# Tensor-engine waits on the two rotating PSUM banks of an attention and layer-norm kernel, merged into one wait per bank

A Trainium2 kernel in raw Bass, reviewed for correctness before it was run.

## The reference

~~~python
import numpy as np
import jax
import jax.numpy as jnp
def _softmax(x, axis=-1):
    return jax.nn.softmax(x, axis=axis)
def _gelu(x):
    return jax.nn.gelu(x, approximate=True)
def _silu(x):
    return jax.nn.silu(x)
def _sigmoid(x):
    return jax.nn.sigmoid(x)
def _layernorm(x, axis=-1, eps=1e-5):
    m = jnp.mean(x, axis=axis, keepdims=True)
    v = jnp.var(x, axis=axis, keepdims=True)
    return (x - m) / jnp.sqrt(v + eps)
def _scatter_add(tgt, idx, src, axis=0):
    return tgt.at[idx].add(src)
def _segment_sum(src, seg, n):
    return jax.ops.segment_sum(src, seg, n)
kernel_name = 'mk_conv_seq_d1_conv_nhwc512_0f6552'
def setup_inputs(seed: int = 0):
    np.random.seed(seed)
    _w = jnp.asarray
    def _rec_inputs():
        import jax
        import jax.numpy as jnp
        _gk = jax.random.key(seed)
        x = -0.0001748 + 1 * jax.random.normal(jax.random.fold_in(_gk, 1), (16, 30, 30, 512), jnp.float32)
        return x
    x = _rec_inputs()
    def _L0_conv_setup():
        import jax, jax.numpy as jnp
        import numpy as np
        D_MODEL = 512
        NUM_HEADS = 8
        BIAS_SIZE = 2 * 30 - 1
        LN_EPS = 1e-05
        def _spatial_bias_matrix(spatial_bias, H, W):
            idx = jnp.arange(H * W)
            hh, ww = (idx // W, idx % W)
            dist = jnp.abs(hh[:, None] - hh[None, :]) + jnp.abs(ww[:, None] - ww[None, :])
            return spatial_bias[:, 0][dist]
        key = jax.random.key(seed)
        ks = jax.random.split(key, 12)
        d = D_MODEL
        s = 1.0 / np.sqrt(d)
        inp = {'x': jax.random.normal(ks[0], (16, 30, 30, d), dtype=jnp.float32), 'wq': jax.random.normal(ks[1], (d, d), dtype=jnp.float32) * s, 'bq': jnp.zeros((d,), jnp.float32), 'wk': jax.random.normal(ks[2], (d, d), dtype=jnp.float32) * s, 'bk': jnp.zeros((d,), jnp.float32), 'wv': jax.random.normal(ks[3], (d, d), dtype=jnp.float32) * s, 'bv': jnp.zeros((d,), jnp.float32), 'wo': jax.random.normal(ks[4], (d, d), dtype=jnp.float32) * s, 'bo': jnp.zeros((d,), jnp.float32), 'ln_gamma': jnp.ones((d,), jnp.float32), 'ln_beta': jnp.zeros((d,), jnp.float32), 'spatial_bias': jax.random.normal(ks[5], (BIAS_SIZE, BIAS_SIZE), dtype=jnp.float32) * 0.02}
        return inp
    _L0_conv_all = _L0_conv_setup()
    _L0_conv_in = {k: v for k, v in _L0_conv_all.items() if k in ('wq', 'bq', 'wk', 'bk', 'wv', 'bv', 'wo', 'bo', 'ln_gamma', 'ln_beta', 'spatial_bias', )}
    del _L0_conv_all
    return {
        "x": x,
        "L0_conv_wq": _L0_conv_in["wq"],
        "L0_conv_bq": _L0_conv_in["bq"],
        "L0_conv_wk": _L0_conv_in["wk"],
        "L0_conv_bk": _L0_conv_in["bk"],
        "L0_conv_wv": _L0_conv_in["wv"],
        "L0_conv_bv": _L0_conv_in["bv"],
        "L0_conv_wo": _L0_conv_in["wo"],
        "L0_conv_bo": _L0_conv_in["bo"],
        "L0_conv_ln_gamma": _L0_conv_in["ln_gamma"],
        "L0_conv_ln_beta": _L0_conv_in["ln_beta"],
        "L0_conv_spatial_bias": _L0_conv_in["spatial_bias"],
    }
def reference(x, L0_conv_wq, L0_conv_bq, L0_conv_wk, L0_conv_bk, L0_conv_wv, L0_conv_bv, L0_conv_wo, L0_conv_bo, L0_conv_ln_gamma, L0_conv_ln_beta, L0_conv_spatial_bias):
    import jax
    import jax.numpy as jnp
    def _L0_conv_ref(x, wq, bq, wk, bk, wv, bv, wo, bo, ln_gamma, ln_beta, spatial_bias):
        import jax, jax.numpy as jnp
        import numpy as np
        D_MODEL = 512
        NUM_HEADS = 8
        BIAS_SIZE = 2 * 30 - 1
        LN_EPS = 1e-05
        def _spatial_bias_matrix(spatial_bias, H, W):
            idx = jnp.arange(H * W)
            hh, ww = (idx // W, idx % W)
            dist = jnp.abs(hh[:, None] - hh[None, :]) + jnp.abs(ww[:, None] - ww[None, :])
            return spatial_bias[:, 0][dist]
        B, H, W, d_model = x.shape
        S = H * W
        d_k = d_model // NUM_HEADS
        x_seq = x.reshape(B, S, d_model)
        def proj(w, b):
            return (x_seq @ w + b).reshape(B, S, NUM_HEADS, d_k).transpose(0, 2, 1, 3)
        q = proj(wq, bq)
        k = proj(wk, bk)
        v = proj(wv, bv)
        scores = jnp.einsum('bhqd,bhkd->bhqk', q, k) / jnp.sqrt(jnp.float32(d_k))
        scores = scores + _spatial_bias_matrix(spatial_bias, H, W)[None, None]
        attn = jax.nn.softmax(scores, axis=-1)
        ctx = jnp.einsum('bhqk,bhkd->bhqd', attn, v)
        ctx = ctx.transpose(0, 2, 1, 3).reshape(B, S, d_model)
        out = ctx @ wo + bo
        resid = out + x_seq
        mu = jnp.mean(resid, axis=-1, keepdims=True)
        var = jnp.mean((resid - mu) ** 2, axis=-1, keepdims=True)
        out = (resid - mu) * jax.lax.rsqrt(var + LN_EPS) * ln_gamma + ln_beta
        return out.reshape(B, H, W, d_model)
    def _gn(v, G=32, eps=1e-5):
        B_, H_, W_, C_ = v.shape
        g = v.reshape(B_, H_, W_, G, C_ // G)
        m = jnp.mean(g, axis=(1, 2, 4), keepdims=True)
        s = jnp.var(g, axis=(1, 2, 4), keepdims=True)
        return ((g - m) / jnp.sqrt(s + eps)).reshape(v.shape)
    def _ln_c(v, eps=1e-6):
        m = jnp.mean(v, axis=-1, keepdims=True)
        s = jnp.var(v, axis=-1, keepdims=True)
        return (v - m) / jnp.sqrt(s + eps)
    def _ln_t(v, eps=1e-5):
        m = jnp.mean(v, axis=-1, keepdims=True)
        s = jnp.var(v, axis=-1, keepdims=True)
        return (v - m) / jnp.sqrt(s + eps)
    def _to_tokens(v):
        B_, H_, W_, C_ = v.shape
        return v.reshape(B_, H_ * W_, C_)
    def _from_tokens(t, like):
        return t.reshape(like.shape)
    x = _L0_conv_ref(x, L0_conv_wq, L0_conv_bq, L0_conv_wk, L0_conv_bk, L0_conv_wv, L0_conv_bv, L0_conv_wo, L0_conv_bo, L0_conv_ln_gamma, L0_conv_ln_beta, L0_conv_spatial_bias)
    return x
_drawn_inputs = setup_inputs
def setup_inputs(seed=0):
    import zlib
    import numpy as np
    out = dict(_drawn_inputs(seed))
    spreads = {'L0_conv_bq': (0.0, 0.8),
     'L0_conv_bk': (0.0, 2.0),
     'L0_conv_bv': (0.0, 0.1),
     'L0_conv_bo': (0.0, 0.1),
     'L0_conv_ln_gamma': (1.0, 0.2),
     'L0_conv_ln_beta': (0.0, 0.1)}
    factors = {'L0_conv_spatial_bias': 39.002}
    for name, (base, spread) in spreads.items():
        noise = np.random.default_rng([zlib.crc32(name.encode()), seed]).standard_normal(out[name].shape)
        drawn = base * np.exp(spread * noise) if base else spread * noise
        out[name] = jnp.asarray(drawn.astype(out[name].dtype))
    for name, factor in factors.items():
        out[name] = (out[name] * factor).astype(out[name].dtype)
    return out
~~~

## The kernel before

This version passed the check below.

Parts that the change does not touch are left out, as marked.

~~~python
from contextlib import ExitStack
import concourse.bass as bass
from concourse import mybir
F32 = mybir.dt.float32
F32R = mybir.dt.float32r
ALU = mybir.AluOpType
ACT = mybir.ActivationFunctionType
B, GRID, D, HEADS = 16, 30, 512, 8
S = GRID * GRID
DK = D // HEADS
TT = 120
NT = -(-S // TT)
LAST = S - (NT - 1) * TT
HALF = S // 2
QUAD = 32
BLOCKS = -(-HALF // QUAD)
SK = BLOCKS * QUAD
KT = D // 128
PAIRS = HEADS // 2
PER_PAIR = GRID // 2
UNITS = PAIRS * PER_PAIR
PER_GROUP = 4
PAIR_GROUPS = -(-PER_PAIR // PER_GROUP)
GROUPS = PAIRS * PAIR_GROUPS
BIAS = 2 * GRID - 1
WIN = HALF // GRID + 2 * (PER_PAIR - 1)
EPS = 1e-5
BIG = 3.0e38
CLAMP = 80.0
PARTS = 3
TERMS = [(0, 0), (0, 1), (1, 0)]
KEY, QUERY = 0, 1
PIECES = [(KEY, 0), (KEY, 1), (QUERY, 0), (QUERY, 1)]
AHEAD = 6
RING = 6
STATS = 3
SLOTS = 4
END = UNITS + 10
PV_UNITS = [4, 8, 12, 16, 20, 24, 28, 30, 34, 38, 42, 46, 50, 54, 58, 60]
XT_UNITS = [30, 30, 32, 32, 34, 34, 36, 36]
SPLIT_UNITS = [0, 0, 4, 7, 8, 11, 14, 16]
FINAL_UNITS = [54, 54, 58, 58, 62, 62, 64, 64]
def group_at(u):
    return {at: g for g, at in enumerate(PV_UNITS)}.get(u)
def pieces(p, js=range(4)):
    return [("piece", p, j) for j in js]
def value(t):
    return ("value", t)
def out(t):
    return ("out", t)
EARLY = [("piece", 1, 2), out(0), ("piece", 1, 3), out(1), out(2), out(3), ("piece", 2, 0), out(4), ("piece", 2, 1),
         out(5), ("piece", 2, 2), out(6), ("piece", 2, 3), out(7)] + pieces(3)
LATE = [value(0), value(1), ("piece", 4, 0), value(2), ("piece", 4, 1), value(3), ("piece", 4, 2), value(4),
        ("piece", 4, 3), value(5), value(6), value(7), ("piece", 5, 0), ("piece", 5, 1)]
PV_STEPS, FULL_STEPS = 2, 8
def place(items, u):
    at, ends, room = {}, {}, 0
    for item in items:
        k = 0
        while k < KT:
            if not room:
                cap = PV_STEPS if u in PV_UNITS or u == 0 else FULL_STEPS
                u, room, used = u + 2, cap, 0
            n = min(room, KT - k)
            at.setdefault(u - 2, []).append((item, k, k + n))
            k, room, used = k + n, room - n, used + n
        e = u - 2
        ends[item] = min(e + (1 if cap == FULL_STEPS and used <= KT else 2), UNITS - 1)
    return at, ends
STEPS, EVICT = place(EARLY, 0)
LATE_STEPS, LATE_EVICT = place(LATE, XT_UNITS[-1])
STEPS = {u: STEPS.get(u, []) + LATE_STEPS.get(u, []) for u in set(STEPS) | set(LATE_STEPS)}
EVICT.update(LATE_EVICT)
SEQUENCE = EARLY + [("xt", t) for t in range(NT)] + LATE
BANK = {item: n % 2 for n, item in enumerate(SEQUENCE)}
PROLOGUE = [("first_xt", t) for t in range(NT)] + pieces(4) + [value(t) for t in range(NT)] + pieces(5, (0, 1)) + [("bv_wo", 0)]
PROLOGUE_STEPS = {-6: [value(0), value(1), value(2)], -4: [value(3), value(4), value(5)],
                  -2: [value(6), value(7)] + pieces(5, (0, 1)) + [("bv_wo", 0)]}
def bank_of(item):
    if item[0] in ("first_xt", "final"):
        return item[1] % 2
# ... lines 82 to 84 left out
def wanted(item, first, last):
    if item[0] == "out":
        return not first
    if item[0] in ("xt", "value") or item[0] == "piece" and item[1] >= PAIRS:
        return not last
    return True
def background(u, first, last):
    work = [("xt", t, 0, KT) for t in range(NT) if XT_UNITS[t] == u and not last]
    work += [(*item, k0, k1) for item, k0, k1 in STEPS.get(u, []) if wanted(item, first, last)]
    if last:
# ... lines 95 to 98 left out
def evicted(u, first, last):
    items = [("xt", t) for t in range(NT) if XT_UNITS[t] + 1 == u and not last]
    items += [item for item in SEQUENCE if EVICT.get(item) == u and wanted(item, first, last)]
    if last:
        items += [("final", t) for t in range(NT) if FINAL_UNITS[t] + 1 == u]
# ... lines 104 to 106 left out
def in_bank(items, bank):
    return [w for w in items if bank_of(w) == bank]
BANKS = 2
COUNTS = [[len(in_bank(PROLOGUE, bank)), len(in_bank(order(True, False), bank)),
           len(in_bank(order(False, False), bank))] for bank in range(BANKS)]
class Image:
    xt = "xt"
    def __init__(self, b, first=False, last=False):
        self.b, self.first, self.last = b, first, last
        self.units = END if last else UNITS
        self.order = order(first, last)
    def start(self, bank):
        before, in_first, in_middle = COUNTS[bank]
        return before + (0 if self.first else (self.b - 1) * in_middle + in_first)
    def use(self, item):
        bank = bank_of(item)
        return self.start(bank) + in_bank(self.order, bank).index(item)
    def unit(self, u):
        return self.b * UNITS + u
    def pair(self, p):
        return self.b * PAIRS + p
    def group(self, g):
        return self.b * GROUPS + g
    def live(self, u):
        return not (self.first and u < 0) and not (self.last and u >= UNITS)
    def background(self, u):
        return background(u, self.first, self.last)
    def evicted(self, u):
        return evicted(u, self.first, self.last) if u >= 0 else []
    def out_tiles(self, u):
        return out_tiles(u, self.first, self.last) if u >= 0 else []
class Prologue:
    b, first, last = -1, True, False
    xt = "first_xt"
    def use(self, item):
        return in_bank(PROLOGUE, bank_of(item)).index(item)
    def pair(self, p):
        return p - PAIRS
def images(eng, body):
    im = Image(0, first=True)
# ... lines 147 to 154 left out
def known(n, least=0):
    return isinstance(n, int) and n <= least
def rows(t):
    return LAST if t == NT - 1 else TT
def value_rows(t):
    half, j = divmod(t, NT // 2)
# ... lines 161 to 163 left out
def attention_layernorm(nc, x, wq, bq, wk, bk, wv, bv, wo, bo, gamma, beta, spatial_bias, out):
    x_t = x.rearrange("b h w d -> b (h w) d")
    out_t = out.rearrange("b h w d -> b (h w) d")
    with ExitStack() as ctx:
        def sb(name, shape, dt=F32):
            return ctx.enter_context(nc.sbuf_tensor(name, shape, dt))
        def sem(name):
            return ctx.enter_context(nc.semaphore(name))
        def dram(name, shape, dt):
            return nc.dram_tensor(name, shape, dt, kind="Internal").ap()
        w_split = dram("w_split", [PAIRS, 128, 2, 2, KT, 128], F32)
        v_dram = dram("v_dram", [2, SK, D], F32)
        bias_grid = dram("bias_grid", [BIAS + 2, BIAS], F32)
# ... lines 177 to 181 left out
        with nc.sbuf_tensor("last_tokens", [TT, NT, D], F32) as last_tokens:
            pass
        xt = sb("xt", [128, 2, KT, S], F32R)
        values = sb("values", [128, 2, BLOCKS, 128])
        stage = sb("stage", [TT, 2, D])
# ... lines 187 to 189 left out
        prob_t = sb("prob_t", [128, 2, PER_GROUP, 2, SK])
        ctx_sb = sb("ctx_sb", [128, PAIRS, S])
        ctx_split = sb("ctx_split", [128, 2, 2, PAIRS, TT], F32R)
        tokens = sb("tokens", [TT, SLOTS, D])
        x_nat = y = tokens
        bo_all = sb("bo_all", [TT, D])
        gamma_all = sb("gamma_all", [TT, D])
        beta_all = sb("beta_all", [TT, D])
        bq_col = sb("bq_col", [128, PAIRS])
        bk_col = sb("bk_col", [128, PAIRS])
        bv_col = sb("bv_col", [128, PAIRS])
        ident = sb("ident", [128, 128])
        own = sb("own", [128, STATS, 2, 4])
# ... lines 203 to 225 left out
        s_ps = ctx.enter_context(nc.psum_tensor("s_ps", [128, 2, 2, 512], F32))
        pv_ps = ctx.enter_context(nc.psum_tensor("pv_ps", [128, 2, 512], F32))
        r_ps = ctx.enter_context(nc.psum_tensor("r_ps", [128, BANKS, 512], F32))
# ... lines 229 to 263 left out
        ctx_kept = sem("ctx_kept")
        bank_full = [sem(f"bank_full{i}") for i in range(BANKS)]
        bank_free = [sem(f"bank_free{i}") for i in range(BANKS)]
        xt_hi_done = sem("xt_hi_done")
        first_x_in = [sem(f"first_x_in{t}") for t in range(NT)]
# ... lines 269 to 286 left out
        block = ctx.enter_context(nc.Block())
        pro = Prologue()
        def first_x(t):
            if t < SLOTS:
# ... lines 291 to 293 left out
        def y_of(t, final):
            return last_tokens[0:rows(t), t, :] if final else y[0:rows(t), t % SLOTS, :]
        def out_no(im, work):
            return NT * (im.b if work[0] == "final" else im.b - 1) + work[1]
        def columns(half):
            return slice(half * HALF, (half + 1) * HALF)
        @block.sync
        def _(sp):
# ... lines 302 to 314 left out
            def keep_split(kind, src, kept, split):
                sp.wait_ge(w_lo, split)
                for part in range(2):
                    for p in range(PAIRS):
                        sp.dma_start(w_split[p, :, kind, part, :, :], src[:, part, :, 128 * p:128 * p + 128].bitcast(F32)
                                     ).then_inc(kept, 16)
            keep_split(KEY, wk_split, wk_kept, 3)
            sp.wait_ge(grid_kept, 16)
            windows = bass.AP(tensor=bias_grid.tensor, offset=bias_grid.offset + GRID - 1,
# ... lines 324 to 338 left out
            def keep_value(im, t):
# ... lines 340 to 342 left out
                if not isinstance(im, Prologue):
                    for i in range(2):
                        sp.wait_ge(v_in[i], 64 * PAIRS // 2 * (im.b + 1))
                        sp.nop(nofuse=True)
                sp.dma_start(v_dram[half, j:j + n, :], stage[0:n, t % 2, :]).then_inc(v_kept[t % 2], 16)
# ... lines 348 to 356 left out
                sp.dma_start(x_nat[0:rows(t), t % SLOTS, :], x_t[b, t * TT:t * TT + rows(t), :]
                             ).then_inc(x_in[t % SLOTS], 16)
            def load_residual(b, t):
                sp.dma_start(y[0:rows(t), t % SLOTS, :], x_t[b, t * TT:t * TT + rows(t), :]
                             ).then_inc(res_in[t % SLOTS], 16)
            def store(im, work):
                t, final = work[1], work[0] == "final"
                b = B - 1 if final else im.b - 1
                sp.wait_ge(shifted, out_no(im, work) + 1)
                sp.nop(nofuse=True)
                sp.dma_start(out_t[b, t * TT:t * TT + rows(t), :], y_of(t, final)).then_inc(stored[t % SLOTS], 16)
            def body(im, u):
                if u % 2 and im.live(u + 5):
                    exchange(im, u + 5)
                if u < 0:
                    for work in PROLOGUE_STEPS.get(u - 1, []):
                        if work[0] == "value":
                            keep_value(pro, work[1])
                    return
                for work in im.evicted(u - 1):
                    if work[0] == "value":
                        keep_value(im, work[1])
                for work in im.out_tiles(u - 4):
                    store(im, work)
                for work in im.out_tiles(u - 5):
                    if work[0] == "out" and work[1] + SLOTS < NT:
                        t = work[1]
                        sp.wait_ge(stored[t % SLOTS], 16 * (NT // SLOTS * (im.b - 1) + t // SLOTS + 1))
                        sp.nop(nofuse=True)
                        load_residual(im.b - 1, t + SLOTS)
                if not im.last:
                    if u == XT_UNITS[0] - 2:
                        for t in range(SLOTS):
                            if im.first:
                                use = ("first_xt", t)
                                sp.wait_ge(bank_full[bank_of(use)], pro.use(use) + 1)
                            else:
                                sp.wait_ge(stored[t], 16 * NT // SLOTS * im.b)
                                sp.nop(nofuse=True)
                            load_x(im.b + 1, t)
                    for t in range(SLOTS):
                        if u == XT_UNITS[t] + 1:
                            use = ("xt", t)
                            sp.wait_ge(bank_full[bank_of(use)], im.use(use) + 1)
                            sp.nop(nofuse=True)
                            load_x(im.b + 1, t + SLOTS)
                    if u == XT_UNITS[-1] + 2:
                        for t in range(SLOTS):
                            use = ("xt", t + SLOTS)
                            sp.wait_ge(bank_full[bank_of(use)], im.use(use) + 1)
                            sp.nop(nofuse=True)
                            load_residual(im.b, t)
                elif u == XT_UNITS[0]:
                    for use in pieces(PAIRS - 1):
                        sp.wait_ge(bank_full[bank_of(use)], im.use(use) + 1)
                    for t in range(NT):
                        sp.dma_start(y_of(t, True), x_t[B - 1, t * TT:t * TT + rows(t), :]).then_inc(last_in[t], 16)
            images(sp, body)
            for i in range(SLOTS):
                sp.wait_ge(stored[i], 16 * (NT // SLOTS) * B)
        @block.tensor
        def _(pe):
            def bank_wait(im, use):
                bank, n = bank_of(use), im.use(use)
                if not known(n):
                    pe.wait_ge(bank_free[bank], n)
            def xt_tile(im, t):
                use = (im.xt, t)
                bank = bank_of(use)
                bank_wait(im, use)
                if isinstance(im, Prologue):
                    tile = first_x(t)
                    pe.wait_ge(first_x_in[t], 16)
                else:
                    tile = x_nat[:, t % SLOTS, :]
                    pe.wait_ge(x_in[t % SLOTS], 16 * (NT // SLOTS * im.b + t // SLOTS + 1))
                n = rows(t) if isinstance(im, Prologue) else TT
                for k in range(KT):
                    last = pe.transpose(r_ps[:, bank, k * TT:k * TT + n], tile[0:n, 128 * k:128 * k + 128], ident[0:n, 0:n])
                last.then_inc(bank_full[bank], 1)
            def piece(im, p, j, k0, k1):
                kind, half = PIECES[j]
                use = ("piece", p, j)
                bank, pair = bank_of(use), im.pair(p)
                if k0 == 0:
                    bank_wait(im, use)
                    if p == PAIRS and j == 0:
                        for t in range(NT):
                            xt_use = (im.xt, t)
                            pe.wait_ge(bank_free[bank_of(xt_use)], im.use(xt_use) + 1)
                    if half == 0:
                        if known(pair):
                            pe.wait_ge(w_lo, kind + 1)
                        else:
                            pe.wait_ge(w_in[kind], 16 * pair)
                for k in range(k0, k1):
                    for i, (a, c) in enumerate(TERMS):
                        last = pe.matmul(r_ps[:, bank, 0:HALF], w_sb[:, kind, a, k, :], xt[:, c, k, columns(half)],
                                         start=(k == 0 and i == 0), stop=(k == KT - 1 and i == PARTS - 1))
                if k1 == KT:
                    last.then_inc(bank_full[bank], 1)
            def value_tile(im, t, k0, k1):
                bank = bank_of(("value", t))
                half, j, n = value_rows(t)
                at = HALF * half + j
                if k0 == 0:
                    bank_wait(im, ("value", t))
                    if t < 2:
                        if isinstance(im, Prologue):
                            pe.wait_ge(w_lo, 5)
                        else:
                            for tt in range(NT):
                                xt_use = (im.xt, tt)
                                pe.wait_ge(bank_free[bank_of(xt_use)], im.use(xt_use) + 1)
                for k in range(k0, k1):
                    for i, (a, c) in enumerate(TERMS):
                        last = pe.matmul(r_ps[0:n, bank, :], xt[:, a, k, at:at + n], wv_sb[:, c, k, :],
                                         start=(k == 0 and i == 0), stop=(k == KT - 1 and i == PARTS - 1))
                if k1 == KT:
                    last.then_inc(bank_full[bank], 1)
            def bv_through_wo(im):
                use = ("bv_wo", 0)
                bank = bank_of(use)
                bank_wait(im, use)
                pe.wait_ge(bv_widened, KT)
                pe.wait_ge(wo_raw, 16)
                for k in range(KT):
                    last = pe.matmul(r_ps[0:TT, bank, :], bv_wide[:, k, :], raw_wo[:, k, :], start=(k == 0), stop=(k == KT - 1))
                last.then_inc(bank_full[bank], 1)
            def out_tile(im, work, k0, k1):
                t = work[1]
                bank = bank_of(work)
                if k0 == 0:
                    bank_wait(im, work)
                    pe.wait_ge(split_lo, out_no(im, work) + 1)
                for k in range(k0, k1):
                    for i, (a, c) in enumerate(TERMS):
                        last = pe.matmul(r_ps[0:TT, bank, :], ctx_split[:, t % 2, a, k, :], wo_sb[:, c, k, :],
                                         start=(k == 0 and i == 0), stop=(k == PAIRS - 1 and i == PARTS - 1))
                if k1 == KT:
                    last.then_inc(bank_full[bank], 1)
            def work_on(im, work, k0=0, k1=KT):
                if work[0] in ("xt", "first_xt"):
                    xt_tile(im, work[1])
                elif work[0] == "piece":
                    piece(im, work[1], work[2], k0, k1)
                elif work[0] == "value":
                    value_tile(im, work[1], k0, k1)
                elif work[0] == "bv_wo":
                    bv_through_wo(im)
                else:
                    out_tile(im, work, k0, k1)
            def scores(im, u):
                p, v = divmod(u, PER_PAIR)
                unit = im.unit(u)
                if v == 0:
                    of = pro if im.first and u == 0 else im
                    for j in range(len(PIECES)):
                        if p == 1 and PIECES[j][0] == KEY:
                            use, n = ("piece", PAIRS + 1, j), im.start(bank_of(("piece", PAIRS + 1, j)))
                        else:
                            use = ("piece", PAIRS if of is pro else p, j)
                            n = of.use(use) + 1
                        pe.wait_ge(bank_free[bank_of(use)], n)
                if not known(unit, 1):
                    pe.wait_ge(scores_min, 2 * (unit - 1))
                pe.nop(nofuse=True)
                for a in range(2):
                    q0 = GRID * (2 * v + a)
                    for r in range(2):
                        row = 2 * QUAD * a + QUAD * r
                        for head in range(2):
                            d = slice(DK * head, DK * head + DK)
                            last = pe.matmul(s_ps[row:row + QUAD, u % 2, head, 0:HALF], q_sb[d, p % 2, q0:q0 + QUAD],
                                             k_sb[d, p % 2, columns(r)], start=True, stop=True, skip_group_check=True)
                last.then_inc(scores_full, 1)
            def context(im, g):
                p, gi = divmod(g, PAIR_GROUPS)
                n, group = group_units(g), im.group(g)
                pe.wait_ge(turned, im.unit(PER_PAIR * p + PER_GROUP * gi + n))
                if gi == 0:
                    pe.wait_ge(v_in[p % 2], 64 * (PAIRS // 2 * im.b + p // 2 + 1))
                if not known(group):
                    pe.wait_ge(ctx_kept, group)
                pe.nop(nofuse=True)
                for j in range(BLOCKS):
                    for a in range(2):
                        half = slice(2 * QUAD * a, 2 * QUAD * a + 2 * QUAD)
                        for head in range(2):
                            d = slice(DK * head, DK * head + DK)
                            last = pe.matmul(pv_ps[d, a, 0:n * GRID].rearrange("d (u w) -> d u w", u=n),
                                             values[half, p % 2, j, d],
                                             prob_t[half, g % 2, 0:n, head, QUAD * j:QUAD * j + GRID],
                                             start=(j == 0), stop=(j == BLOCKS - 1), skip_group_check=True)
                last.then_inc(pv_full, 1)
            pe.wait_ge(ident_ok, 1)
            for t in range(NT):
                work_on(pro, ("first_xt", t))
            for work in pieces(4):
                work_on(pro, work)
            pe.wait_ge(cleared, 3)
            def body(im, u):
                if u % 2 == 0:
                    for x in (u + AHEAD, u + AHEAD + 1):
                        if im.live(x):
                            scores(im, x)
                if u < 0:
                    for work in PROLOGUE_STEPS.get(u, []):
                        work_on(pro, work)
                    return
                if u == 0 and not im.first:
                    context(Before(im), GROUPS - 1)
                g = group_at(u)
                if g is not None:
                    context(im, g)
                for work in im.background(u):
                    work_on(im, work[:-2], *work[-2:])
            images(pe, body)
        @block.scalar
        def _(act):
            def weight_hi(dst, src, scale=1.0):
                nc.scalar.activation(dst, src, ACT.Copy, scale=scale).then_inc(w_hi, 1)
            def xt_hi(im, t):
                m, bank = rows(t), bank_of((im.xt, t))
                act.wait_ge(bank_full[bank], im.use((im.xt, t)) + 1)
                nc.scalar.activation(xt[:, 0, :, t * TT:t * TT + m],
                                     r_ps[:, bank, 0:KT * TT].rearrange("p (k t) -> p k t", k=KT)[:, :, 0:m],
                                     ACT.Copy).then_inc(xt_hi_done, 1)
            def keep_piece(im, p, j):
                kind, half = PIECES[j]
                use = ("piece", p, j)
                bank, pair = bank_of(use), im.pair(p)
                if not known(pair, 1):
                    act.wait_ge(scores_full, PER_PAIR * (pair - 1))
                act.wait_ge(bank_full[bank], im.use(use) + 1)
                dst, bias = (q_sb, bq_col) if kind == QUERY else (k_sb, bk_col)
                nc.scalar.activation(dst[:, p % 2, columns(half)], r_ps[:, bank, 0:HALF], ACT.Identity,
                                     bias=bias[:, p % PAIRS:p % PAIRS + 1]).then_inc(bank_free[bank], 1)
                if half and not (im.last and p == PAIRS - 1):
                    if im is pro:
                        act.wait_ge((wk_kept, wq_kept)[kind], 16 * 2 * PAIRS)
                    act.dma_start(w_sb[:, kind, :, :, :].bitcast(F32), w_split[(p + 1) % PAIRS, :, kind]
                                  ).then_inc(w_in[kind], 16)
            def stage_value(im, t):
                use = ("value", t)
                bank = bank_of(use)
                half, j, n = value_rows(t)
                if im is pro and t < 2:
                    act.wait_ge(v_padded, 32)
                else:
                    act.wait_ge(v_kept[t % 2], 16 * (NT // 2 * (im.b + 1) + t // 2))
                act.wait_ge(bank_full[bank], im.use(use) + 1)
                nc.scalar.activation(stage[0:n, t % 2, :], r_ps[0:n, bank, :], ACT.Copy).then_inc(bank_free[bank], 1)
                act.wait_ge(bank_free[bank], im.use(use) + 1)
                act.nop(nofuse=True).then_inc(v_staged, 1)
            def load_values(im, p):
# ... lines 613 to 637 left out
            def keep_context(im, g):
                p, gi = divmod(g, PAIR_GROUPS)
                n, q0 = group_units(g), gi * PER_GROUP * 2 * GRID
                act.wait_ge(pv_full, im.group(g) + 1)
                if p == 0 and not im.first:
                    act.wait_ge(split_lo, NT * (im.b - 1) + 2 * gi + 2)
                nc.scalar.activation(
                    ctx_sb[:, p, q0:q0 + n * 2 * GRID].rearrange("d (u a w) -> d u a w", u=n, a=2),
                    pv_ps[:, :, 0:n * GRID].rearrange("d a (u w) -> d u a w", u=n), ACT.Copy).then_inc(ctx_kept, 1)
            act.wait_ge(wk_raw, 16)
            weight_hi(w_sb[:, KEY, 0, :, :], raw_wk[:, :, 0:128])
            act.wait_ge(wq_raw, 16)
            weight_hi(w_sb[:, QUERY, 0, :, :], raw_wq[:, :, 0:128], -float(DK) ** -0.5)
            for t in range(NT):
                xt_hi(pro, t)
            weight_hi(wk_split[:, 0], raw_wk)
            weight_hi(wq_split[:, 0], raw_wq, -float(DK) ** -0.5)
            act.wait_ge(columns_in, 48)
            act.wait_ge(bq_scaled, 1)
            for j in range(len(PIECES)):
                keep_piece(pro, 4, j)
            act.wait_ge(wv_raw, 16)
            act.wait_ge(wk_kept, 16 * 2 * PAIRS)
            weight_hi(wv_sb[:, 0, :, :], raw_wv)
            def body(im, u):
                if im.live(u + AHEAD):
                    exponentials(im, u + AHEAD)
                if u % 2 and im.live(u + 3):
                    ratios(im, u + 3)
                if u < 0:
                    for work in PROLOGUE_STEPS.get(u - 1, []):
                        if work[0] == "value":
                            stage_value(pro, work[1])
                        elif work[0] == "piece":
                            keep_piece(pro, *work[1:])
                    if u == -3:
                        act.wait_ge(wo_raw, 16)
                        act.wait_ge(wq_kept, 16 * 2 * PAIRS)
                        weight_hi(wo_sb[:, 0, :, :], raw_wo)
                    return
                for at, p in ((0, 0), (3, 1), (18, 2), (32, 3)):
                    if u == at:
                        load_values(im, p)
                if u == 1 and not im.first:
                    keep_context(Before(im), GROUPS - 1)
                g = group_at(u - 1)
                if g is not None:
                    keep_context(im, g)
                for work in im.evicted(u):
                    if work[0] == "xt":
                        xt_hi(im, work[1])
                    elif work[0] == "piece":
                        keep_piece(im, *work[1:])
                    elif work[0] == "value":
# ... lines 692 to 694 left out
        def _(dve):
# ... lines 696 to 711 left out
            nc.vector.memset(q_sb[:, :, S:S + 2], 0.0).then_inc(cleared, 1)
            weight_lo(1, w_sb[:, KEY, 1, :, :], w_sb[:, KEY, 0, :, :], raw_wk[:, :, 0:128], 1.0)
            weight_lo(2, w_sb[:, QUERY, 1, :, :], w_sb[:, QUERY, 0, :, :], raw_wq[:, :, 0:128], -float(DK) ** -0.5)
            dve.wait_ge(columns_in, 48)
            nc.vector.tensor_scalar(bq_col[:, :], bq_col[:, :], -float(DK) ** -0.5, None, ALU.mult
                                    ).then_inc(bq_scaled, 1)
            def xt_lo(im, t):
                use = (im.xt, t)
                m, bank = rows(t), bank_of(use)
                dve.wait_ge(xt_hi_done, NT * (im.b + 1) + t + 1)
                nc.vector.tensor_tensor(xt[:, 1, :, t * TT:t * TT + m],
                                        r_ps[:, bank, 0:KT * TT].rearrange("p (k t) -> p k t", k=KT)[:, :, 0:m],
                                        xt[:, 0, :, t * TT:t * TT + m].bitcast(F32), ALU.subtract
                                        ).then_inc(bank_free[bank], 1)
            def biased_scores(im, u):
                unit, v = im.unit(u), u % PER_PAIR
# ... lines 728 to 742 left out
            def turn(im, u):
# ... lines 744 to 746 left out
                dve.wait_ge(prob_done, 2 * im.unit(u) + 2)
                if v % PER_GROUP == 0 and not known(group, 1):
                    dve.wait_ge(pv_full, group - 1)
                nc.vector.transpose(out=prob_t[:, g % 2, v % PER_GROUP, :, :].rearrange("p h k -> p (h k)"),
                                    in_=prob[:, u % RING, :, :].rearrange("p h k -> p (h k)")).then_inc(turned, 1)
            def out_sum(im, work):
                t, final = work[1], work[0] == "final"
                y = y_of(t, final)
                i, m, n = t % SLOTS, rows(t), out_no(im, work) + 1
                bank, use = bank_of(work), im.use(work)
                dve.wait_ge(bank_full[bank], use + 1)
                dve.wait_ge(res_bias, n)
                nc.vector.tensor_tensor(y, r_ps[0:m, bank, :], y, ALU.add).then_inc(bank_free[bank], 1)
                dve.wait_ge(bank_free[bank], use + 1)
                nc.vector.bn_stats(stats[0:m, i, :], y).then_inc(stats_done, 1)
                dve.wait_ge(stats_done, n)
# ... lines 763 to 771 left out
            for t in range(NT):
                xt_lo(pro, t)
            weight_lo(3, wk_split[:, 1], wk_split[:, 0], raw_wk, 1.0)
            weight_lo(4, wq_split[:, 1], wq_split[:, 0], raw_wq, -float(DK) ** -0.5)
# ... lines 776 to 784 left out
            def body(im, u):
                if im.live(u):
                    turn(im, u)
                if u % 2 == 0 and im.live(u + 2):
                    weights(im, u + 2)
                if im.live(u + AHEAD):
                    biased_scores(im, u + AHEAD)
                if u < 0:
                    if u == -3:
                        weight_lo(6, wo_sb[:, 1, :, :], wo_sb[:, 0, :, :], raw_wo, 1.0)
                    if u == -1:
                        dve.wait_ge(small_in, 16 * 3)
                        use = ("bv_wo", 0)
                        bank = bank_of(use)
                        dve.wait_ge(bank_full[bank], pro.use(use) + 1)
                        nc.vector.tensor_tensor(bo_all[:, :], r_ps[0:TT, bank, :], bo_all[:, :], ALU.add
                                                ).then_inc(bank_free[bank], 1)
                        dve.wait_ge(bank_free[bank], pro.use(use) + 1)
                        dve.wait_ge(w_lo, 6)
                    return
                for work in im.evicted(u):
                    if work[0] == "xt":
                        xt_lo(im, work[1])
                    elif work[0] in ("out", "final"):
# ... lines 809 to 813 left out
        def _(pool):
# ... lines 815 to 843 left out
            def split_context(im, work):
                t, m, n = work[1], rows(work[1]), out_no(im, work)
                of = im.b if work[0] == "final" else im.b - 1
                pool.wait_ge(ctx_kept, GROUPS * of + GROUPS - PAIR_GROUPS + t // 2 + 1)
                if t >= 2:
                    use = (work[0], t - 2)
                    pool.wait_ge(bank_full[bank_of(use)], im.use(use) + 1)
                elif work[0] == "final":
                    use = ("out", NT - 2 + t)
                    pool.wait_ge(bank_full[bank_of(use)], im.use(use) + 1)
                pool.nop(nofuse=True)
                src = ctx_sb[:, :, t * TT:t * TT + m]
# ... lines 856 to 859 left out
            def add_bias(im, work):
                t, final = work[1], work[0] == "final"
                y = y_of(t, final)
                if final:
                    pool.wait_ge(last_in[t], 16)
                else:
                    pool.wait_ge(res_in[t % SLOTS], 16 * (NT // SLOTS * (im.b - 1) + t // SLOTS + 1))
                nc.gpsimd.tensor_tensor(y, y, bo_all[0:rows(t), :], ALU.add).then_inc(res_bias, 1)
# ... lines 868 to 884 left out
            def body(im, u):
                if u % 2 == 0 and im.live(u + 2):
                    totals(im, u + 2)
                if im.live(u + 2):
                    normalise(im, u + 2)
                if u % 2 and im.live(u + 3):
                    leads(im, u + 3)
                if u < 0:
                    if u == -1:
                        use = ("bv_wo", 0)
                        pool.wait_ge(bank_free[bank_of(use)], pro.use(use) + 1)
                    return
                for work in im.out_tiles(u - 2):
# ... lines 898 to 902 left out
                for t in range(NT):
                    if SPLIT_UNITS[t] == u and not im.first:
                        split_context(im, ("out", t))
                    if FINAL_UNITS[t] - 2 == u and im.last:
                        split_context(im, ("final", t))
            images(pool, body)
class Before:
# ... lines 910 to 913 left out
    def pair(self, p):
        return self.b * PAIRS + p
    def group(self, g):
        return self.b * GROUPS + g
_INS = ["x", "L0_conv_wq", "L0_conv_bq", "L0_conv_wk", "L0_conv_bk", "L0_conv_wv", "L0_conv_bv", "L0_conv_wo",
        "L0_conv_bo", "L0_conv_ln_gamma", "L0_conv_ln_beta", "L0_conv_spatial_bias"]
def kernel(**inputs):
# ... lines 921 to 926 left out
    for name in _INS:
        a = _np.ascontiguousarray(inputs[name])
        arrays[f"in_{name}"] = a
        args.append(nc.dram_tensor(f"in_{name}", a.shape, _mybir.dt.from_np(a.dtype), kind="ExternalInput").ap())
    out = nc.dram_tensor("out", (B, GRID, GRID, D), _mybir.dt.float32, kind="ExternalOutput").ap()
# ... lines 932 to 935 left out
~~~

## The change

The tensor engine waited on `bank_free` once for every transposed token tile and once for every projection piece, although each semaphore only counts upward. Uses of a bank are strictly serial, so the last use in a bank implies all earlier ones. The change adds `xt_ready`, which waits once per bank for the last `xt` tile. It also rewrites the gate at the head of `scores` to wait once per bank for the last piece a pair needs, falling back on the count at the image's start where the keys were made in the previous image.

~~~diff
--- before.py
+++ after.py
@@ -433,18 +433,20 @@
                 n = rows(t) if isinstance(im, Prologue) else TT
                 for k in range(KT):
                     last = pe.transpose(r_ps[:, bank, k * TT:k * TT + n], tile[0:n, 128 * k:128 * k + 128], ident[0:n, 0:n])
                 last.then_inc(bank_full[bank], 1)
+            def xt_ready(im):
+                for bank in range(BANKS):
+                    use = [(im.xt, t) for t in range(NT) if bank_of((im.xt, t)) == bank][-1]
+                    pe.wait_ge(bank_free[bank], im.use(use) + 1)
             def piece(im, p, j, k0, k1):
                 kind, half = PIECES[j]
                 use = ("piece", p, j)
                 bank, pair = bank_of(use), im.pair(p)
                 if k0 == 0:
                     bank_wait(im, use)
                     if p == PAIRS and j == 0:
-                        for t in range(NT):
-                            xt_use = (im.xt, t)
-                            pe.wait_ge(bank_free[bank_of(xt_use)], im.use(xt_use) + 1)
+                        xt_ready(im)
                     if half == 0:
                         if known(pair):
                             pe.wait_ge(w_lo, kind + 1)
                         else:
@@ -464,11 +466,9 @@
                     if t < 2:
                         if isinstance(im, Prologue):
                             pe.wait_ge(w_lo, 5)
                         else:
-                            for tt in range(NT):
-                                xt_use = (im.xt, tt)
-                                pe.wait_ge(bank_free[bank_of(xt_use)], im.use(xt_use) + 1)
+                            xt_ready(im)
                 for k in range(k0, k1):
                     for i, (a, c) in enumerate(TERMS):
                         last = pe.matmul(r_ps[0:n, bank, :], xt[:, a, k, at:at + n], wv_sb[:, c, k, :],
                                          start=(k == 0 and i == 0), stop=(k == KT - 1 and i == PARTS - 1))
@@ -510,15 +510,12 @@
                 p, v = divmod(u, PER_PAIR)
                 unit = im.unit(u)
                 if v == 0:
                     of = pro if im.first and u == 0 else im
-                    for j in range(len(PIECES)):
-                        if p == 1 and PIECES[j][0] == KEY:
-                            use, n = ("piece", PAIRS + 1, j), im.start(bank_of(("piece", PAIRS + 1, j)))
-                        else:
-                            use = ("piece", PAIRS if of is pro else p, j)
-                            n = of.use(use) + 1
-                        pe.wait_ge(bank_free[bank_of(use)], n)
+                    for bank in range(BANKS):
+                        mine = pieces(PAIRS if of is pro else p, (2, 3) if p == 1 else range(4))
+                        mine = [of.use(use) + 1 for use in mine if bank_of(use) == bank]
+                        pe.wait_ge(bank_free[bank], mine[-1] if mine else im.start(bank))
                 if not known(unit, 1):
                     pe.wait_ge(scores_min, 2 * (unit - 1))
                 pe.nop(nofuse=True)
                 for a in range(2):
~~~

## The check

The check is the build for the chip, then a run in the instruction-level simulator with its race detector on. The run must end, and the outputs must be finite and agree with the reference within bounds. The ways it can end:

A. it passes
B. a data race: two accesses to the same memory (SBUF, PSUM or DRAM) that nothing orders, a PSUM bank conflict among them
C. a semaphore race: a wait that different increments can meet, or an increment or clear that is not ordered with a wait and can change what the wait sees
D. deadlock or hang: instructions wait on each other for ever, whether the build finds the cycle, the simulator stops, or the run times out
E. NaN or inf turns up in an output or on the way
F. wrong values: finite, but they differ from the reference by more than the check allows
G. a read of memory that was never written or still holds another tile's data, or an access out of bounds
H. the build refuses the kernel: no space, an operand or instruction that the hardware rules do not allow, or a check of the builder such as low-precision accumulation
I. the chip stops the program with an error

## The review, before the run

**Is the last use enough?** `bank_wait` holds use n of a bank until `bank_free[bank]` is at least n. The evicting engine first waits on `bank_full`, or, in `xt_lo`, on `xt_hi_done`, which ACT raises after its own wait on `bank_full`. Increments from ACT and DVE on one bank are therefore serial, and a count of n+1 covers every earlier use. Dropping the smaller waits loses no ordering, so no data race or semaphore race follows.

**`xt_ready`.** In `SEQUENCE`, `EARLY` has 18 items, so `("xt", t)` sits at 18+t and its bank is t % 2. `first_xt` uses the same parity. The last tiles are 6 (bank 0) and 7 (bank 1), and these gave the largest old waits. In the prologue both waits are for 4, and all eight transposes are issued before `pieces(4)`. In the loop, `xt` 6 and 7 precede `value(0)` in unit 36. The last image wants neither `value` nor piece 4. Safe.

**The gate in `scores`, pair by pair.** Banks follow position parity in `SEQUENCE`:
- Pieces (1,2) and (1,3) are at 0 and 2, both bank 0.
- Pieces (2,0) to (2,3) are at 6, 8, 10 and 12, all bank 0.
- Pieces (3,j) are at 14 to 17, in both banks.
- Pieces (4,j) are at 28, 30, 32 and 34, all bank 0.
- Pieces (5,0) and (5,1) are at 38 and 39, banks 0 and 1.

For p=1, bank 0 waits for (1,3) and bank 1 falls back on `im.start(1)`, which covers (5,1). This equals the strongest old waits. For p=2, and for p=4 in a running image, bank 1 also takes `im.start(1)`. That count covers only earlier images, so it adds a wait that is already met or soon will be. For p=3 both lists are non-empty.

**The first unit is the doubtful place.** At `im.first and u == 0`, `of` is `pro` and the needed pieces are `pieces(4)`, all bank 0. Bank 0 waits for `pro.use(("piece", 4, 3)) + 1` = 8: four `first_xt` and four pieces, all issued already.

Bank 1 has an empty `mine`, so the line becomes a wait for `im.start(1)`. For the first image `start` returns `before`, which is `len(in_bank(PROLOGUE, 1))`, the whole prologue. Bank 1 holds `first_xt` 1, 3, 5, 7 (four), values 1, 2, 3, 4, 5, 7 (six) and piece (5,1). That makes 11, or 12 if `bv_wo` is also there.

What has PE issued by then? Before `images(pe, body)` it has run only the `first_xt` tiles and `pieces(4)`. `body` at u=-6 calls `scores(im, 0)` first, since u + AHEAD is 0 and live. Only afterwards does it run `PROLOGUE_STEPS.get(u, [])`, which holds `value(0)` to `value(2)`. The other values, piece (5,1) and `bv_wo` come at -4 and -2.

So `bank_free[1]` can reach 4 and no more, while PE waits for at least 11. The missing increments are evictions of matmuls that stand behind this wait in PE's own in-order stream. ACT's `stage_value` and `keep_piece` wait on `bank_full` for those matmuls, and no other engine can raise the count. PE never passes its first `scores`. Every engine that needs scores or later bank uses then stalls.

The old code avoided this. With `of is pro` and p=0 it waited only on the banks of the four pieces, and `im.start` was used only for p == 1, after the whole prologue had been issued. The new fallback applies to any bank without a piece.

**Other points.** PSUM regions, shapes, dtypes, matmul start/stop flags, DMA and arithmetic are untouched. `mine[-1]` and `im.start(bank)` are the same kinds of count that the waits already accepted, so the build should take them. No bad value can reach the output, because the run stops before any score is computed.

Least trust: `mine[-1] if mine else im.start(bank)` on the first image's unit 0.

A 3%, B 1%, C 2%, D 91%, E 0.5%, F 1%, G 0.5%, H 0.5%, I 0.5%.
Forecast: D.

## The result

The version deadlocked.

~~~text
DeadlockException: Deadlock detected!
simulate(): machine quiescent with 14 timeline(s) still parked — deadlock:
  core 0 I-10127: parked on SemWait { wait: SyncWait { sync_type: semaphore, id: 122, ant_name: Some("scores_full"), wait_mode: sem_ge_imm, wait_value: Some(1), wait_reg: None }, receive_overhead_ns: 11 }
  core 0 I-103: parked on SemWait { wait: SyncWait { sync_type: semaphore, id: 124, ant_name: Some("exp_done"), wait_mode: sem_ge_imm, wait_value: Some(4), wait_reg: None }, receive_overhead_ns: 0 }
  core 0 I-12429: parked on SemWait { wait: SyncWait { sync_type: semaphore, id: 125, ant_name: Some("exchanged0"), wait_mode: sem_ge_imm, wait_value: Some(64), wait_reg: None }, receive_overhead_ns: 35 }
  core 0 I-12431: parked on DeviceAcquire { device: Engine { engine: Pool, component: WAIT_STAGE }, role: OTHER, parts: DeviceParts { mask: 65535, mode: 0 } }
  core 0 I-1343: parked on SemWait { wait: SyncWait { sync_type: semaphore, id: 141, ant_name: Some("bank_free1"), wait_mode: sem_ge_imm, wait_value: Some(11), wait_reg: None }, receive_overhead_ns: 12 }
  core 0 I-8000: parked on DeviceAcquire { device: Engine { engine: Activation, component: WAIT_STAGE }, role: OTHER, parts: DeviceParts { mask: 65535, mode: 0 } }
  core 0 I-8000: parked on SemWait { wait: SyncWait { sync_type: semaphore, id: 123, ant_name: Some("scores_min"), wait_mode: sem_ge_imm, wait_value: Some(1), wait_reg: None }, receive_overhead_ns: 8 }
  core 0 I-8002: parked on DeviceAcquire { device: Engine { engine: Activation, component: WAIT_STAGE }, role: OTHER, parts: DeviceParts { mask: 65535, mode: 0 } }
  core 0 I-8004: parked on DeviceAcquire { device: Engine { engine: Activation, component: WAIT_STAGE }, role: OTHER, parts: DeviceParts { mask: 65535, mode: 0 } }
  core 0 I-8006: parked on DeviceAcquire { device: Engine { engine: Activation, component: WAIT_STAGE }, role: OTHER, parts: DeviceParts { mask: 65535, mode: 0 } }
  core 0 I-8008: parked on DeviceAcquire { device: Engine { engine: Activation, component: WAIT_STAGE }, role: OTHER, parts: DeviceParts { mask: 65535, mode: 0 } }
  Core 0: ACT waits for DVE, DVE waits for PE, PE waits for ACT.
  The program has branches, so an instruction said to be still to come may never run.
  Core 0: ACT is stuck at I-8000 (Activation, kernel.py:628): scores_min (Sem123) is 0 and must be >= 1. DVE I-14810 (ISA, kernel.py:732) would add 1, but comes 2 instructions after I-10127, where DVE is stuck; 359 more instructions would add to it.
[cut]
~~~

## The repair

A later version passed the same check. Against the failing version:

~~~diff
--- before.py
+++ after.py
@@ -508,19 +508,22 @@
                     out_tile(im, work, k0, k1)
             def scores(im, u):
                 p, v = divmod(u, PER_PAIR)
                 unit = im.unit(u)
                 if v == 0:
                     of = pro if im.first and u == 0 else im
                     for bank in range(BANKS):
                         mine = pieces(PAIRS if of is pro else p, (2, 3) if p == 1 else range(4))
                         mine = [of.use(use) + 1 for use in mine if bank_of(use) == bank]
-                        pe.wait_ge(bank_free[bank], mine[-1] if mine else im.start(bank))
+                        if mine:
+                            pe.wait_ge(bank_free[bank], mine[-1])
+                        elif p == 1:
+                            pe.wait_ge(bank_free[bank], im.start(bank))
                 if not known(unit, 1):
                     pe.wait_ge(scores_min, 2 * (unit - 1))
                 pe.nop(nofuse=True)
                 for a in range(2):
                     q0 = GRID * (2 * v + a)
                     for r in range(2):
                         row = 2 * QUAD * a + QUAD * r
                         for head in range(2):
                             d = slice(DK * head, DK * head + DK)
~~~

## Why

The fault is in the rewritten gate of `scores`: `pe.wait_ge(bank_free[bank], mine[-1] if mine else im.start(bank))`. The fallback `im.start(bank)` now applies to every bank that holds none of the wanted pieces. Before the change it applied only under `p == 1`.

For the first unit, `of = pro if im.first and u == 0 else im` gives `pro`, and the wanted pieces are `pieces(4)`. In `SEQUENCE` they stand at 28, 30, 32 and 34, so all four are in bank 0. For bank 1 `mine` is empty. `im.start(1)` of the first image returns `before`, the number of bank 1 uses in the whole `PROLOGUE`.

- `first_xt` 1, 3, 5 and 7: four.
- Values 1, 2, 3, 4, 5 and 7, at positions 27, 29, 31, 33, 35 and 37: six.
- Piece (5,1), at position 39: one.

The total is 11, which is the parked wait: `bank_free1`, `wait_value: Some(11)`. It leaves no place for `bv_wo` in bank 1.

Now the code order on PE. The `first_xt` transposes and `pieces(4)` come first. In `body` at u = -6, `scores(im, 0)` follows, since u + `AHEAD` is 0. `PROLOGUE_STEPS.get(u, [])`, with the first values, comes only after it. When PE reaches the wait, only the four transposes in bank 1 have been issued, and `xt_lo` raises `bank_free[1]` to 4. The other seven increments belong to evictions of matmuls that stand behind the wait in PE's own stream. PE therefore cannot pass, whatever the other engines do.

The tool reports the same stop as a ring of engines. DVE is parked on `scores_full` >= 1, which the last matmul of the first `scores` would raise, after PE's wait. ACT is parked on `scores_min` >= 1, and the DVE instruction that would raise it comes two after the place where DVE is stuck. ACT's `stage_value` and `keep_piece` for the remaining bank 1 uses come later in its stream than `exponentials(im, u + AHEAD)` for unit 0. So PE waits for ACT, ACT for DVE and DVE for PE. The matmuls behind PE's own wait would block it even without that ring.

The repair's `if mine:` keeps the wait on the last piece in a bank. Its `elif p == 1:` limits the fallback to pair 1, whose key pieces were made by the prologue or the previous image. At unit 0, PE then waits only on bank 0, for a count of 8, and all eight of those uses are issued before `body`.

This is a cure. The q and k data of unit 0 come from four pieces in bank 0, evicted in order, so the removed wait protected nothing. The repair also drops the fallback for p = 2 and p = 4. Those waits were for counts of earlier work and did not cause the stop.

The repair leaves `xt_ready` as it was and the later version passed, so that part of the change is not at fault.

The printed message gives no source line for I-1343, and the loop in `images` is left out. The value 11, together with `scores_full` still short of 1, ties the wait to the first `scores`. A run of the failing version with only the bank 1 wait at unit 0 removed was not run.

## On a chip

It would hang on the chip too, though that was not run: the wait needs increments that depend on matmuls behind it in the same PE program, which the code shows. The Trainium skill's page "Debugging Trainium Hangs" lists an unsatisfiable set of semaphore waits among the usual causes of a kernel hang.

## The review in hindsight

The review was right. The deciding step was to put real numbers on the empty list at unit 0: `im.start(1)` as at least 11, against 4 uses of bank 1 issued before `body`. It then noted that `scores` stands ahead of `PROLOGUE_STEPS` in PE's stream.

It left the count at 11 or 12 because the bank of `bv_wo` is in lines left out. The run shows 11, and either number blocks. It explained the stop by PE's own order and said that the engines needing scores would stall behind it. The tool named the ring through ACT and DVE, which is consistent with that.

Clearing `xt_ready` was also right, since the later version kept it and passed.

## What to carry to other kernels

When several waits are merged into one per semaphore, check each group that had no wait before: a default count there is a new wait, not a weaker old one. Work out the default for the first trip as well as for the steady state. Compare it with the increments whose producers stand ahead of the wait in the waiting engine's own stream; a count that needs work placed behind it can never be met.
